# A change to a kernel

A Trainium2 kernel in raw Bass. Each change is traced through the code before it is run; then its result is given, and at the end why.

## The kernel

This version passes the check below. Parts that the changes do not touch are left out, as marked.

~~~python
from contextlib import ExitStack
import concourse.bass as bass
from concourse import mybir
F32 = mybir.dt.float32
F32R = mybir.dt.float32r
BF16 = mybir.dt.bfloat16
I32 = mybir.dt.int32
ALU = mybir.AluOpType
ACT = mybir.ActivationFunctionType
AX = mybir.AxisListType.X
P = 128
GROUP = 4
EPS = 1e-5
ATTN_EPS = 1e-6
CAP_FACTOR = 0.5
class Stream:
    def __init__(self, sem):
        self.sem, self.count, self.queue, self.seen = sem, 0, [], {}
    def _waits(self, after):
        need = {}
        for event in after:
            if event is not None:
                sem, value = event
                if self.seen.get(id(sem), 0) < value:
                    self.seen[id(sem)] = value
                    need[id(sem)] = (sem, value)
        for sem, value in need.values():
            self.queue.append(lambda eng, sem=sem, value=value: eng.wait_ge(sem, value))
    def do(self, instruction, *after):
        self._waits(after)
        self.count += 1
        self.queue.append(lambda eng: instruction(eng).then_inc(self.sem, 1))
        return self.sem, self.count
    def quiet(self, instruction, *after):
        self._waits(after)
        self.queue.append(instruction)
    def dma(self, ring, transfer, *after):
        sem, value, before = ring.next()
        self._waits((*after, before))
        self.queue.append(lambda eng: transfer(eng).then_inc(sem, 16))
        return sem, value
    def wait(self, *after):
        self._waits(after)
# ... lines 44 to 46 left out
class Ring:
    def __init__(self, sems):
        self.sems, self.values, self.used = sems, [0] * len(sems), 0
    def next(self):
        i = self.used % len(self.sems)
        before = (self.sems[i], self.values[i]) if self.values[i] else None
# ... lines 53 to 55 left out
    def all(self):
        return [(s, v) for s, v in zip(self.sems, self.values) if v]
def build(nc, x_in, ln1_w, ln1_b, wq, bq, wk, bk, wv, bv, wo, bo, ln2_w, ln2_b,
          fc_w, fc_b, proj_w, proj_b, w_switch, b_switch, w1, b1, w2, b2, out):
    B, N, D = x_in.shape
    T = B * N
    NT = T // P
    NG = NT // GROUP
    KD = D // P
    HEADS = 16
    HD = D // HEADS
    HID = fc_w.shape[1]
    KM = HID // P
    E = b_switch.shape[0]
    CAP = int(CAP_FACTOR * T / E)
    SLOTS = E * CAP
    ST = CAP // P
    EH = w1.shape[2]
    KE = EH // P
    ROW = 2 * D + 2
    ID_COL, SC_COL = 2 * D, 2 * D + 1
    GT = GROUP * P
    NOWHERE = 1 << 16
    assert KD == 2 and HEADS * HD == D and KE % 2 == 0 and ST == 2
    x_rows = x_in.rearrange("b n d -> (b n) d")
    out_rows = out.rearrange("b n d -> (b n) d")
    slots_dram = [nc.dram_tensor(f"slots{i}", [SLOTS, ROW], F32).ap() for i in range(2)]
    mid_rows = nc.dram_tensor("mid_rows", [T, D], F32).ap()
    with ExitStack() as ctx:
        def sem(name):
            return ctx.enter_context(nc.semaphore(name))
        def ring(name, n):
            return Ring([sem(f"{name}{i}") for i in range(n)])
        pe, dve, act, pool, sp = (Stream(sem(f"s_{n}")) for n in ("pe", "dve", "act", "pool", "sp"))
        rings = []
# ... lines 91 to 93 left out
        r_const = new_ring("d_const", 8)
        r_weight = new_ring("d_weight", 4)
        r_x = new_ring("d_x", 8)
        r_rows = new_ring("d_rows", 4)
        r_store = new_ring("d_store", 8)
        r_scatter = new_ring("d_scatter", 12)
        r_final = new_ring("d_final", 4)
        def tile(stack, name, shape, dt=F32):
            return stack.enter_context(nc.sbuf_tensor(name, shape, dt))
        bank = [ctx.enter_context(nc.psum_tensor(f"bank{i}", [P, 512], F32)) for i in range(8)]
        ident = tile(ctx, "ident", [P, P])
        upto = tile(ctx, "upto", [P, P], BF16)
        ones_bf = tile(ctx, "ones_bf", [P, P], BF16)
# ... lines 107 to 115 stand in the diff
        cols = tile(ctx, "cols", [P, col_rows])
        C_FCB = E * KE
# ... lines 118 to 126 stand in the diff
        down_w = [tile(ctx, f"down_w{i}", [P, KM, D], F32R) for i in range(2)]
        def f32(ap):
            return ap.bitcast(F32)
        def product(dst, left, right, first, last, *after, signal=True):
            (lh, ll), (rh, rl) = left, right
            pe.quiet(lambda e: e.matmul(dst, lh, rh, start=first, stop=False, skip_group_check=True), *after)
            pe.quiet(lambda e: e.matmul(dst, lh, rl, start=False, stop=False, skip_group_check=True))
            go = pe.do if signal else pe.quiet
            return go(lambda e: e.matmul(dst, ll, rh, start=False, stop=last, skip_group_check=True))
        def add_bias(dst, rows, first, *after):
            pe.quiet(lambda e: e.matmul(dst, ones_two[:, 0:P], rows, start=first, stop=False,
                                        skip_group_check=True), *after)
        def turn(dst, src, *after, start=True, stop=True, signal=True):
# ... lines 140 to 258 stand in the diff
                            dst[:, i], feat[:, k], switch_w[:, k], start=k == 0, stop=False,
# ... lines 260 to 335 stand in the diff
            def allocate(self, stack, name):
                self.slot_rows = [tile(stack, f"{name}_slots{i}", [P, ST, ROW]) for i in range(3)]
                self.xt = tile(stack, f"{name}_xt", [P, KD, CAP])
                self.xts = [[tile(stack, f"{name}_xt{b}{i}", [P, KD, CAP], F32R) for i in range(2)] for b in range(2)]
# ... lines 340 to 348 stand in the diff
                b = sp.dma(r_weight, lambda e: e.dma_start(r2[:], w2[e_].rearrange("(k p) n -> p k n", p=P)), *after)
                return a, b
            def split_weights(self, e_, got, *after):
                (h1, l1), (h2, l2) = self.w1s[e_ % 2], self.w2s[e_ % 2]
                r1, r2 = self.raw1, self.raw2
                e = dve.do(lambda e: e.tensor_copy(h1[:], r1[:]), got[0], *after)
                a = dve.do(lambda e: e.tensor_tensor(l1[:], r1[:], f32(h1[:]), ALU.subtract), e)
# ... lines 356 to 371 stand in the diff
                        buf[:], slots[x * CAP:(x + 1) * CAP, :].rearrange("(s p) r -> p s r", p=P)),
                        *arrived, *fin_read.get(x - 3, ()))
                fin_read = {}
                def turn_rows(x):
                    buf = self.slot_rows[x % 3]
# ... lines 377 to 381 left out
                    src = dst[:].rearrange("p (k c) -> p k c", k=KD)
# ... lines 383 to 412 left out
                h_read, h_lo, down_done = {}, {}, {}
                def down(x, j):
                    u = x * pairs + j
                    dst = bank[2 + x % 2]
                    hi, lo = self.w2s[x % 2]
# ... lines 418 to 424 stand in the diff
                        for s in range(ST):
                            e = product(dst[:, s * D:(s + 1) * D],
                                        (hh[:, i, s * P:(s + 1) * P], hl[:, i, s * P:(s + 1) * P]),
                                        (hi[:, m], lo[:, m]), False, m == KE - 1, h_lo[u],
# ... lines 429 to 432 left out
                def finish(x, e_y):
                    dst, buf = bank[2 + x % 2], self.slot_rows[x % 3]
# ... lines 435 to 450 left out
                for u in range(E * pairs + lag):
                    x, j = divmod(u, pairs)
                    if x < E:
                        if j == 0 and x + 1 < E:
                            got = self.load_weights(x + 1, *split[x])
# ... lines 456 to 461 stand in the diff
                        if pj == pairs - 1:
                            if px + 3 < E:
                                load_rows(px + 3)
                    if x < E and j == lag - 1 and x + 1 < E:
                        split[x + 1] = self.split_weights(x + 1, got, down_done.get((x - 1) * pairs + pairs - 1),
# ... lines 467 to 524 stand in the diff
            z = many("z_", 6, [P, D])
            zn = many("zn_", 2, [P, D])
            stz = many("stz_", 3, [P, 10])
            stn = many("stn_", 3, [P, 10])
# ... lines 529 to 540 left out
            xa = many("xa_", 3, [P, D])
# ... lines 542 to 547 left out
            B_TURN, B_QK, B_V, B_ACC, B_S, B_UP, B_DOWN = 0, 1, 2, 3, 4, 5, 6
            ev = {}
            def got(*key):
                return ev.get(key)
            last_read = {i: None for i in range(8)}
# ... lines 553 to 559 stand in the diff
            def stat_x(n):
                st = stz[n % 3]
                e = dve.do(lambda e: e.bn_stats(st[:, 0:6], x1[n % 9][:]), got("x1", n), got("z", n - 3))
                rstd(st, e, ("stz", n))
            def norm_z(n):
                st, s2 = stz[n % 3], stn[n % 3]
# ... lines 566 to 570 left out
            def norm_zn(n):
                st = stn[n % 3]
# ... lines 573 to 612 left out
                ev["feat", n] = last_read[B_QK] = dve.do(lambda e: e.scalar_tensor_tensor(
                    out=feats[n % 2][:], in0=bank[B_QK][:], scalar=0.0, in1=soft[0][:], op0=ALU.max, op1=ALU.add),
                    ev["soft", n], got("pk", n - 2), got("pkp", n - 2))
# ... lines 616 to 692 left out
                e = ev["xa", n] = last_read[B_V] = dve.do(lambda e: e.tensor_tensor(
                    xa[n % 3][:], bank[B_V][:, 0:D], z[n % 6][:], ALU.add), ev["wo", n], got("xr", n - 3),
                    got("hn", n - 3))
# ... lines 696 to 751 left out
                    ev["x2", n] = last_read[B_DOWN + t // 2] = dve.do(lambda e, n=n, src=src: e.tensor_tensor(
                        rb.row(n)[:, D:2 * D], src, xr[n % 12][:], ALU.add), ev["down", g * KM + KM - 1],
                        ev["xr", n], *rb.place_free(n))
# ... lines 755 to 758 left out
            for s in range(NT + 24):
# ... lines 760 to 780 left out
                on(2, feat)
                on(3, scale_scores)
                gp, jp = divmod(s - 11, GROUP)
                if 0 <= gp < NG:
# ... lines 785 to 792 stand in the diff
                if fc:
                    up_mid(g, 2 * j + 1)
                    down_mid(g, 2 * j)
                on(4, low_o)
                for first in (15, 16):
# ... lines 798 to 813 stand in the diff
        with ExitStack() as phase:
            ex_b = Experts(weight_buffers(phase, "b"))
            ex_b.allocate(phase, "xb")
            got0 = ex_b.load_weights(0)
            ex_b.run(slots_dram[1], out_rows, ex_b.split_weights(0, got0), done_mid, done_mid)
        sp.wait(*[v for r in rings for v in r.all()])
        block = ctx.enter_context(nc.Block())
        @block.sync
        def _(eng):
            sp.play(eng)
        @block.gpsimd
        def _(eng):
            pool.play(eng)
        @block.scalar
        def _(eng):
# ... lines 829 to 840 left out
def kernel(**inputs):
# ... lines 842 to 847 left out
    for name in _INS:
        a = _np.ascontiguousarray(inputs[name])
        arrays[f"in_{name}_dram"] = a
        args.append(nc.dram_tensor(f"in_{name}_dram", a.shape, _mybir.dt.from_np(a.dtype), kind="ExternalInput").ap())
    for i, (shape, dtype) in enumerate(_OUTS):
        dt = _mybir.dt.from_np(_np.dtype(dtype))
        args.append(nc.dram_tensor(f"out_{i}_dram", shape, dt, kind="ExternalOutput").ap())
# ... lines 855 to 857 left out
~~~

## The check

Each version is built for the chip and then run in the instruction-level simulator with its race detector on. The run must end, and the outputs must be finite and agree with the reference within bounds. A version can fail by a data race, a semaphore race, a deadlock, NaN or inf, wrong values, a read of memory that it has not written, or a refusal by the build. The simulator fills memory that was never written with NaN and refuses most reads of bytes that still belong to an earlier tile.

## Change 1, to the kernel above

~~~diff
--- before.py
+++ after.py
@@ -107,9 +107,8 @@
         ones_row = tile(ctx, "ones_row", [1, P])
         ones_two = tile(ctx, "ones_two", [2, P], F32R)
         token_id = tile(ctx, "token_id", [P, NT], I32)
-        expert_i = tile(ctx, "expert_i", [P, 2, GROUP, E], I32)
-        expert_f = tile(ctx, "expert_f", [P, 2, GROUP, E])
-        slot_base, first_wins = expert_f[:, 0], expert_f[:, 1]
+        expert_i = tile(ctx, "expert_i", [P, GROUP, E], I32)
+        first_wins = tile(ctx, "first_wins", [P, GROUP, E])
         switch_w = tile(ctx, "switch_w", [P, KD, E])
         switch_b = tile(ctx, "switch_b", [1, E])
         col_rows = E * KE + KM + 4 * KD
@@ -118,9 +117,17 @@
         C_LN = C_FCB + KM
         BO, PB = 3 * D, 4 * D
         bias_rows = tile(ctx, "bias_rows", [2, 5 * D], F32R)
+        b2_rows = tile(ctx, "b2_rows", [2, E * D], F32R)
         seen_sum = tile(ctx, "seen_sum", [P, 2, E], BF16)
-        minus_half = tile(ctx, "minus_half", [P, 1])
+        minus_half = tile(ctx, "minus_half", [P, GROUP])
         e_mh = pool.do(lambda e: e.memset(minus_half[:], -0.5))
+        BIAS = 2 * D
+        with ExitStack() as once:
+            col_src = tile(once, "col_src", [col_rows, P])
+            bias_raw = tile(once, "bias_raw", [2, (5 + E) * D])
+            bias_high = [tile(once, f"bias_high{i}", [2, BIAS], F32R) for i in range(2)]
+            low_row = tile(once, "low_row", [2, 1])
+            blank = tile(once, "blank", [P, ROW])
         qkv_w = [tile(ctx, f"qkv_w{i}", [P, KD, 3 * D], F32R) for i in range(2)]
         o_w = [tile(ctx, f"o_w{i}", [P, KD, D], F32R) for i in range(2)]
         up_w = [tile(ctx, f"up_w{i}", [P, KD, HID], F32R) for i in range(2)]
@@ -140,119 +147,115 @@
             go = pe.do if signal else pe.quiet
             return go(lambda e: e.matmul(dst, src, ident[:], is_transpose=True, start=start, stop=stop,
                                          skip_group_check=True), *after)
-        with ExitStack() as once:
-            raw = tile(once, "raw", [P, KM * D])
-            raw2 = tile(once, "raw2", [P, KM * D])
-            col_src = tile(once, "col_src", [col_rows, P])
-            bias_raw = tile(once, "bias_raw", [1, 5 * D])
-            bias_low = tile(once, "bias_low", [1, 5 * D], F32R)
-            blank = tile(once, "blank", [P, ROW])
-            e_ident0 = pool.do(lambda e: e.memset(ident[:], 0.0))
-            e_upto0 = pool.do(lambda e: e.memset(upto[:], 1.0))
-            e_ident = pool.do(lambda e: e.affine_select(
-                out=ident[:], in_=ident[:], compare_op=ALU.not_equal, fill=1.0, base=0,
-                pattern=[[-1, P]], channel_multiplier=1), e_ident0)
-            e_upto = pool.do(lambda e: e.affine_select(
-                out=upto[:], in_=upto[:], compare_op=ALU.is_ge, fill=0.0, base=0,
-                pattern=[[1, P]], channel_multiplier=-1), e_upto0)
-            e_blank0 = pool.do(lambda e: e.memset(blank[:], 0.0))
-            e_blank = pool.do(lambda e: e.memset(blank[:, ID_COL:ID_COL + 1].bitcast(I32), NOWHERE), e_blank0)
-            e_ids = pool.do(lambda e: e.iota(token_id[:], pattern=[[P, NT]], base=0, channel_multiplier=1))
-            pool.do(lambda e: e.iota(expert_i[:, 0], pattern=[[0, GROUP], [CAP, E]], base=0, channel_multiplier=0))
-            e_iota = pool.do(lambda e: e.iota(expert_i[:, 1], pattern=[[0, GROUP], [-1, E]], base=E,
-                                              channel_multiplier=0))
-            e_ones = dve.do(lambda e: e.memset(ones_bf[:], 1.0))
-            dve.do(lambda e: e.memset(ones_row[:], 1.0))
-            dve.do(lambda e: e.memset(f32(ones_two[:]), 1.0))
-            dve.do(lambda e: e.memset(seen_sum[:], 0.0))
-            e_consts = dve.do(lambda e: e.tensor_copy(expert_f[:], expert_i[:]), e_iota)
-            e_blank_rows = [sp.dma(r_store, lambda e, s=s: e.dma_start(
-                s.rearrange("(c p) r -> p c r", p=P),
-                blank[:].unsqueeze(1).broadcast_to([P, SLOTS // P, ROW])), e_blank) for s in slots_dram]
+        e_ident0 = pool.do(lambda e: e.memset(ident[:], 0.0))
+        e_upto0 = pool.do(lambda e: e.memset(upto[:], 1.0))
+        e_blank0 = pool.do(lambda e: e.memset(blank[:], 0.0))
+        e_ident = pool.do(lambda e: e.affine_select(
+            out=ident[:], in_=ident[:], compare_op=ALU.not_equal, fill=1.0, base=0,
+            pattern=[[-1, P]], channel_multiplier=1), e_ident0)
+        e_upto = pool.do(lambda e: e.affine_select(
+            out=upto[:], in_=upto[:], compare_op=ALU.is_ge, fill=0.0, base=0,
+            pattern=[[1, P]], channel_multiplier=-1), e_upto0)
+        e_blank = pool.do(lambda e: e.memset(blank[:, ID_COL:ID_COL + 1].bitcast(I32), NOWHERE), e_blank0)
+        e_ids = pool.do(lambda e: e.iota(token_id[:], pattern=[[P, NT]], base=0, channel_multiplier=1))
+        e_iota = pool.do(lambda e: e.iota(expert_i[:], pattern=[[0, GROUP], [-1, E]], base=E, channel_multiplier=0))
+        e_ones = dve.do(lambda e: e.memset(ones_bf[:], 1.0))
+        dve.do(lambda e: e.memset(ones_row[:], 1.0))
+        dve.do(lambda e: e.memset(f32(ones_two[:]), 1.0))
+        dve.do(lambda e: e.memset(seen_sum[:], 0.0))
+        e = dve.do(lambda e: e.memset(low_row[:], -1.0))
+        e_low_row = dve.do(lambda e: e.memset(low_row[0:1, :], 0.0), e)
+        e_consts = dve.do(lambda e: e.tensor_copy(first_wins[:], expert_i[:]), e_iota)
+        def load_constants():
+            nonlocal e_sw, e_sb
             e_sw = sp.dma(r_const, lambda e: e.dma_start(switch_w[:], w_switch.rearrange("(k p) e -> p k e", p=P)))
             e_sb = sp.dma(r_const, lambda e: e.dma_start(switch_b[:], b_switch.unsqueeze(0)))
             col_parts = [(b1.rearrange("e (m p) -> (e m) p", p=P), E * KE), (fc_b.rearrange("(m p) -> m p", p=P), KM)]
             col_parts += [(v.rearrange("(m p) -> m p", p=P), KD) for v in (ln1_w, ln1_b, ln2_w, ln2_b)]
-            e_cols, at = [], 0
+            at = 0
             for src, n in col_parts:
                 e_cols.append(sp.dma(r_const, lambda e, src=src, at=at, n=n: e.dma_start(col_src[at:at + n, :], src)))
                 at += n
-            e_brow = [sp.dma(r_const, lambda e, v=v, i=i: e.dma_start(bias_raw[:, i * D:(i + 1) * D], v.unsqueeze(0)))
-                      for i, v in enumerate((bq, bk, bv, bo, proj_b))]
-            e = turn(bank[0][:, 0:col_rows], col_src[:], e_ident, *e_cols) if col_rows == P else pe.do(
-                lambda e: e.matmul(bank[0][:, 0:col_rows], col_src[:], ident[0:col_rows, 0:col_rows],
-                                   is_transpose=True, start=True, stop=True), e_ident, *e_cols)
-            e_cols_t = dve.do(lambda e: e.tensor_copy(cols[:], bank[0][:, 0:col_rows]), e)
-            e = dve.do(lambda e: e.tensor_copy(bias_rows[0:1, :], bias_raw[:]), *e_brow)
-            e = dve.do(lambda e: e.tensor_tensor(bias_low[:], bias_raw[:], f32(bias_rows[0:1, :]), ALU.subtract), e)
-            e_bias = sp.dma(r_const, lambda e: e.dma_start(f32(bias_rows[1:2, :]), f32(bias_low[:])), e)
-            e_mid_w = []
-            raws = [raw, raw2]
-            free = [None, None]
-            loads = [
-                (qkv_w, [(wq, 0, D), (wk, D, D), (wv, 2 * D, D)], 3 * D, KD),
-                (o_w, [(wo, 0, D)], D, KD),
-                (up_w, [(fc_w, 0, HID)], HID, KD),
-                (down_w, [(proj_w, 0, D)], D, KM),
-            ]
-            for i, (dst, parts, width, k) in enumerate(loads):
-                buf = raws[i % 2][:, 0:k * width].rearrange("p (k n) -> p k n", k=k)
-                got = [sp.dma(r_weight, lambda e, w=w, c=c, n=n, buf=buf: e.dma_start(
-                    buf[:, :, c:c + n], w.rearrange("(k p) n -> p k n", p=P)), free[i % 2]) for w, c, n in parts]
-                e = act.do(lambda e, dst=dst, buf=buf: e.copy(dst[0][:], buf), *got)
-                free[i % 2] = pool.do(lambda e, dst=dst, buf=buf: e.tensor_tensor(
-                    dst[1][:], buf, f32(dst[0][:]), ALU.subtract), e)
-                e_mid_w.append(free[i % 2])
-        once_done = [e_cols_t, e_bias, *e_mid_w, *e_blank_rows, *((s.sem, s.count) for s in (dve, pool, act))]
+            parts = [(v.unsqueeze(0), i * D, D) for i, v in enumerate((bq, bk, bv, bo, proj_b))]
+            parts.append((b2.rearrange("e d -> (e d)").unsqueeze(0), 5 * D, E * D))
+            for v, c, n in parts:
+                e_brow.append(sp.dma(r_const, lambda e, v=v, c=c, n=n: e.dma_start(
+                    bias_raw[:, c:c + n], v.broadcast_to([2, n]))))
+        def use_constants():
+            e = pe.do(lambda e: e.matmul(bank[0][:, 0:col_rows], col_src[:], ident[0:col_rows, 0:col_rows],
+                                         is_transpose=True, start=True, stop=True), e_ident, *e_cols)
+            last = dve.do(lambda e: e.tensor_copy(cols[:], bank[0][:, 0:col_rows]), e)
+            done = [None, None]
+            for u, c in enumerate(range(0, (5 + E) * D, BIAS)):
+                n = min(BIAS, (5 + E) * D - c)
+                high = bias_high[u % 2][:, 0:n]
+                pieces = [(bias_rows, c, c, min(c + n, 5 * D)), (b2_rows, max(c, 5 * D) - 5 * D, max(c, 5 * D), c + n)]
+                e = dve.do(lambda e, c=c, n=n, high=high: e.tensor_copy(high, bias_raw[:, c:c + n]), *e_brow,
+                           done[u % 2])
+                for dst, d0, a, b in pieces:
+                    if a < b:
+                        done[u % 2] = dve.do(lambda e, dst=dst, d0=d0, a=a, b=b, c=c, high=high:
+                                             e.scalar_tensor_tensor(
+                                                 out=dst[:, d0:d0 + b - a], in0=f32(high[:, a - c:b - c]),
+                                                 scalar=low_row[:, 0:1], in1=bias_raw[:, a:b], op0=ALU.mult,
+                                                 op1=ALU.add), e, e_low_row)
+            return [last, *done]
+        e_sw = e_sb = None
+        e_cols, e_brow, e_blank_rows = [], [], []
+        def blank_slots(i):
+            e_blank_rows.append(sp.dma(r_store, lambda e: e.dma_start(
+                slots_dram[i].rearrange("(c p) r -> p c r", p=P),
+                blank[:].unsqueeze(1).broadcast_to([P, SLOTS // P, ROW])), e_blank))
         class Router:
-            def __init__(self, stack, name, depth, slots, passed, turn_bank, small_bank):
+            def __init__(self, stack, name, depth, slots, passed):
                 self.slots, self.passed, self.depth = slots, passed, depth
-                self.turn_bank, self.small_bank = turn_bank, small_bank
                 self.rows = [tile(stack, f"{name}_rows{i}", [P, ROW]) for i in range(depth)]
                 self.feat = [tile(stack, f"{name}_feat{i}", [P, KD, P]) for i in range(2 * GROUP)]
-                self.stat = [tile(stack, f"{name}_stat{i}", [P, 10]) for i in range(2 * GROUP)]
-                self.result = [tile(stack, f"{name}_pass{i}", [P, D]) for i in range(4)]
-                self.log = tile(stack, f"{name}_log", [P, GROUP, E])
+                self.stat = [tile(stack, f"{name}_stat{i}", [P, GROUP, 6]) for i in range(2)]
+                self.mean_var = [tile(stack, f"{name}_mv{i}", [P, GROUP, 2]) for i in range(2)]
+                self.rstd = [tile(stack, f"{name}_rstd{i}", [P, GROUP]) for i in range(2)]
+                self.result = [tile(stack, f"{name}_pass{i}", [P, D]) for i in range(GROUP)]
                 self.tmp = tile(stack, f"{name}_tmp", [P, GROUP, E])
-                self.hot = tile(stack, f"{name}_hot", [P, GROUP, E])
-                self.hot_bf = tile(stack, f"{name}_hotb", [P, GROUP, E], BF16)
-                self.ex = tile(stack, f"{name}_ex", [P, GROUP, E])
-                self.small = tile(stack, f"{name}_small", [P, 8, GROUP])
+                self.hot = [tile(stack, f"{name}_hot{i}", [P, GROUP, E], BF16) for i in range(2)]
+                self.ex = [tile(stack, f"{name}_ex{i}", [P, GROUP, E]) for i in range(2)]
+                self.recent = tile(stack, f"{name}_recent", [P, E])
+                self.best = [tile(stack, f"{name}_best{i}", [P, 2, GROUP]) for i in range(2)]
+                self.small = tile(stack, f"{name}_small", [P, 6, GROUP])
                 self.dest = [tile(stack, f"{name}_dest{i}", [P, GROUP], I32) for i in range(2)]
-                self.sent, self.stored = {}, {}
-                self.filled, self.std, self.norm, self.featd = {}, {}, {}, {}
+                self.sent, self.stored, self.norm, self.featd, self.logits_done = {}, {}, {}, {}, {}
+                self.hot_ready, self.exped, self.counted, self.chosen, self.dispatched = {}, {}, {}, {}, {}
                 self.row_free = {}
-                self.pass_free = {}
-                self.group_done = self.bank_read = None
-                self.group_logits = {}
-                self.recent = tile(stack, f"{name}_seen", [P, E])
+                self.seen_ready = self.scale_read = None
             def row(self, n):
                 return self.rows[n % self.depth]
             def place_free(self, n):
                 return self.row_free.get(n - self.depth, ())
-            def stats(self, n, ready):
-                st = self.stat[n % (2 * GROUP)]
-                x = self.row(n)[:, D:2 * D]
-                e = dve.do(lambda e: e.bn_stats(st[:, 0:6], x), ready, self.norm.get(n - 2 * GROUP))
-                e = dve.do(lambda e: e.bn_aggr(st[:, 6:8], st[:, 0:6]), e)
-                e = dve.do(lambda e: e.tensor_scalar(st[:, 7:8], st[:, 7:8], EPS, None, ALU.add), e)
-                self.std[n] = pool.do(lambda e: e.tensor_tensor(st[:, 8:9], st[:, 7:8], minus_half[:], ALU.pow), e)
-            def normed(self, n, bank_free):
-                st, row, feat = self.stat[n % (2 * GROUP)], self.row(n), self.feat[n % (2 * GROUP)]
+            def tiles(self, g):
+                return range(g * GROUP, (g + 1) * GROUP)
+            def stats(self, g, ready):
+                st, mv, rs = self.stat[g % 2], self.mean_var[g % 2], self.rstd[g % 2]
+                es = [dve.do(lambda e, i=i, n=n: e.bn_stats(st[:, i], self.row(n)[:, D:2 * D]), ready[n])
+                      for i, n in enumerate(self.tiles(g))]
+                es = [dve.do(lambda e, i=i: e.bn_aggr(mv[:, i], st[:, i]), es[i], self.norm.get((g - 1) * GROUP - 1))
+                      for i in range(GROUP)]
+                e = pool.do(lambda e: e.tensor_scalar(rs[:], mv[:, :, 1], EPS, None, ALU.add), *es,
+                            self.norm.get((g - 1) * GROUP - 1))
+                self.std = pool.do(lambda e: e.tensor_tensor(rs[:], rs[:], minus_half[:], ALU.pow), e)
+            def normed(self, n, dst, bank_free):
+                g, i = divmod(n, GROUP)
+                mv, rs, row, feat = self.mean_var[g % 2], self.rstd[g % 2], self.row(n), self.feat[n % (2 * GROUP)]
                 self.norm[n] = dve.do(lambda e: e.tensor_scalar(
-                    row[:, 0:D], row[:, D:2 * D], st[:, 6:7], st[:, 8:9], ALU.subtract, ALU.mult),
-                    self.std[n], *self.place_free(n))
-                dst = self.turn_bank
+                    row[:, 0:D], row[:, D:2 * D], mv[:, i, 0:1], rs[:, i:i + 1], ALU.subtract, ALU.mult),
+                    self.std, *self.place_free(n))
                 for k in range(KD):
                     e = turn(dst[:, k * P:(k + 1) * P], row[:, k * P:(k + 1) * P], self.norm[n], *bank_free,
                              signal=k == KD - 1)
                 self.featd[n] = act.do(lambda e: e.copy(feat[:], dst[:, 0:D].rearrange("p (k t) -> p k t", k=KD)),
-                                       e, self.group_logits.get(n // GROUP - 2) if n >= 2 * GROUP else None)
+                                       e, self.logits_done.get(g - 2))
                 return self.featd[n]
-            def logits(self, g, bank_free):
-                dst = self.small_bank[:, 0:GROUP * E].rearrange("p (t e) -> p t e", t=GROUP)
-                for i in range(GROUP):
-                    n = g * GROUP + i
+            def logits(self, g, dst, *bank_free):
+                self.dst = dst = dst[:, 0:GROUP * E].rearrange("p (t e) -> p t e", t=GROUP)
+                for i, n in enumerate(self.tiles(g)):
                     feat = self.feat[n % (2 * GROUP)]
                     for k in range(KD):
                         pe.quiet(lambda e, i=i, k=k, feat=feat: e.matmul(
@@ -260,76 +263,80 @@
                             skip_group_check=True), self.featd[n], *bank_free)
                     e = pe.do(lambda e, i=i: e.matmul(dst[:, i], ones_row[:], switch_b[:], start=False, stop=True,
                                                       skip_group_check=True))
-                self.group_logits[g] = e
+                self.logits_done[g] = e
             def choose(self, g):
-                src = self.small_bank[:, 0:GROUP * E].rearrange("p (t e) -> p t e", t=GROUP)
-                sm, wide = self.small, [P, GROUP, E]
-                e = dve.do(lambda e: e.tensor_copy(self.log[:], src), self.group_logits[g], self.group_done)
-                self.bank_read = e
-                e_max = dve.do(lambda e: e.tensor_reduce(sm[:, 0], self.log[:], AX, ALU.max), e)
+                src, best, wide = self.dst, self.best[g % 2], [P, GROUP, E]
+                hot, ex = self.hot[g % 2], self.ex[g % 2]
+                e_max = dve.do(lambda e: e.tensor_reduce(best[:, 0], src, AX, ALU.max), self.logits_done[g],
+                               self.dispatched.get(g - 2))
                 e = dve.do(lambda e: e.tensor_tensor(
-                    self.tmp[:], self.log[:], sm[:, 0].unsqueeze(2).broadcast_to(wide), ALU.is_ge), e_max)
-                e = dve.do(lambda e: e.tensor_tensor(self.tmp[:], self.tmp[:], first_wins, ALU.mult), e)
-                e = dve.do(lambda e: e.tensor_reduce(sm[:, 1], self.tmp[:], AX, ALU.max), e)
-                e = dve.do(lambda e: e.tensor_tensor(
-                    self.hot[:], first_wins, sm[:, 1].unsqueeze(2).broadcast_to(wide), ALU.is_equal), e)
-                self.hot_ready = dve.do(lambda e: e.tensor_copy(self.hot_bf[:], self.hot[:]), e)
-                self.shifted = dve.do(lambda e: e.tensor_tensor(
-                    self.log[:], self.log[:], sm[:, 0].unsqueeze(2).broadcast_to(wide), ALU.subtract), e)
-            def count(self, g):
-                dst = self.small_bank[:, 0:GROUP * E].rearrange("p (t e) -> p t e", t=GROUP)
-                self.exped = act.do(lambda e: e.activation(self.ex[:], self.log[:], ACT.Exp), self.shifted)
-                e_seen = self.seen_ready
+                    self.tmp[:], src, best[:, 0].unsqueeze(2).broadcast_to(wide), ALU.is_ge), e_max,
+                    self.dispatched.get(g - 1))
+                e_sub = dve.do(lambda e: e.tensor_tensor(
+                    ex[:], src, best[:, 0].unsqueeze(2).broadcast_to(wide), ALU.subtract), e_max)
+                e = dve.do(lambda e: e.tensor_tensor(self.tmp[:], self.tmp[:], first_wins[:], ALU.mult), e)
+                e = dve.do(lambda e: e.tensor_reduce(best[:, 1], self.tmp[:], AX, ALU.max), e)
+                self.hot_ready[g] = self.chosen[g] = dve.do(lambda e: e.tensor_tensor(
+                    hot[:], first_wins[:], best[:, 1].unsqueeze(2).broadcast_to(wide), ALU.is_equal), e)
+                self.shifted = e_sub
+                return e_sub
+            def soften(self, g):
+                ex = self.ex[g % 2]
+                self.exped[g] = act.do(lambda e: e.activation(ex[:], ex[:], ACT.Exp), self.shifted)
+            def count(self, g, dst, *bank_free):
+                self.cdst = dst = dst[:, 0:GROUP * E].rearrange("p (t e) -> p t e", t=GROUP)
+                hot = self.hot[g % 2]
                 for i in range(GROUP):
-                    pe.quiet(lambda e, i=i: e.matmul(dst[:, i], upto[:], self.hot_bf[:, i], start=True, stop=False,
-                                                     skip_group_check=True), self.hot_ready, self.bank_read)
+                    pe.quiet(lambda e, i=i: e.matmul(dst[:, i], upto[:], hot[:, i], start=True, stop=False,
+                                                     skip_group_check=True), self.hot_ready[g], *bank_free)
                     for j in range(i):
-                        pe.quiet(lambda e, i=i, j=j: e.matmul(dst[:, i], ones_bf[:], self.hot_bf[:, j], start=False,
+                        pe.quiet(lambda e, i=i, j=j: e.matmul(dst[:, i], ones_bf[:], hot[:, j], start=False,
                                                               stop=False, skip_group_check=True))
-                    e = pe.do(lambda e, i=i, g=g: e.matmul(dst[:, i], ones_bf[:], seen_sum[:, g % 2], start=False,
-                                                           stop=True, skip_group_check=True), e_seen)
-                self.counted = e
-            def dispatch(self, g):
-                src = self.small_bank[:, 0:GROUP * E].rearrange("p (t e) -> p t e", t=GROUP)
-                sm, dest = self.small, self.dest[g % 2]
-                e = dve.do(lambda e: e.tensor_tensor(self.tmp[:], src, self.hot[:], ALU.mult), self.counted)
-                self.bank_read = e
-                e1 = dve.do(lambda e: e.tensor_reduce(sm[:, 2], self.tmp[:], AX, ALU.add), e)
-                e = dve.do(lambda e: e.tensor_tensor(self.tmp[:], slot_base, self.hot[:], ALU.mult), e1)
-                e2 = dve.do(lambda e: e.tensor_reduce(sm[:, 3], self.tmp[:], AX, ALU.add), e)
-                e = dve.do(lambda e: e.tensor_scalar(sm[:, 4], sm[:, 2], float(CAP), float(NOWHERE), ALU.is_gt,
-                                                     ALU.mult), e1)
-                e = dve.do(lambda e: e.scalar_tensor_tensor(out=sm[:, 3], in0=sm[:, 2], scalar=-1.0, in1=sm[:, 3],
-                                                            op0=ALU.add, op1=ALU.add), e2)
-                e_dest = dve.do(lambda e: e.tensor_tensor(dest[:], sm[:, 3], sm[:, 4], ALU.add), e,
-                                *[self.sent.get(n) for n in range((g - 2) * GROUP, (g - 1) * GROUP)])
+                    e = pe.do(lambda e, i=i: e.matmul(dst[:, i], ones_bf[:], seen_sum[:, g % 2], start=False,
+                                                      stop=True, skip_group_check=True), self.seen_ready)
+                self.counted[g] = e
                 if g + 1 < NG:
                     e = dve.do(lambda e: e.tensor_reduce(
-                        self.recent[:], self.hot[:].rearrange("p t e -> p e t"), AX, ALU.add), e_dest)
-                    self.seen_ready = dve.do(lambda e, g=g: e.tensor_tensor(
-                        seen_sum[:, (g + 1) % 2], self.recent[:], seen_sum[:, g % 2], ALU.add), e)
-                e = dve.do(lambda e: e.tensor_reduce(sm[:, 5], self.ex[:], AX, ALU.add), self.exped)
-                e = dve.do(lambda e: e.reciprocal(sm[:, 6], sm[:, 5]), e)
-                e = dve.do(lambda e: e.reciprocal(sm[:, 7], sm[:, 6]), e)
+                        self.recent[:], hot[:].rearrange("p t e -> p e t"), AX, ALU.add), self.seen_ready)
+                    self.seen_ready = dve.do(lambda e: e.tensor_tensor(
+                        seen_sum[:, (g + 1) % 2], self.recent[:], seen_sum[:, g % 2], ALU.add), e,
+                        self.counted.get(g - 1))
+            def dispatch(self, g):
+                src, sm, dest, best = self.cdst, self.small, self.dest[g % 2], self.best[g % 2]
+                hot, ex = self.hot[g % 2], self.ex[g % 2]
+                e_read = dve.do(lambda e: e.tensor_tensor(self.tmp[:], src, hot[:], ALU.mult), self.counted[g],
+                                self.chosen[g])
+                e_s = dve.do(lambda e: e.tensor_reduce(sm[:, 3], ex[:], AX, ALU.add), self.exped[g],
+                             self.dispatched.get(g - 1), self.scale_read)
+                e1 = dve.do(lambda e: e.tensor_reduce(sm[:, 0], self.tmp[:], AX, ALU.add), e_read)
+                e_s = dve.do(lambda e: e.reciprocal(sm[:, 4], sm[:, 3]), e_s)
+                e2 = dve.do(lambda e: e.tensor_scalar(sm[:, 1], sm[:, 0], float(CAP), float(NOWHERE), ALU.is_gt,
+                                                      ALU.mult), e1)
+                e3 = dve.do(lambda e: e.scalar_tensor_tensor(out=sm[:, 2], in0=best[:, 1], scalar=float(-CAP),
+                                                             in1=sm[:, 0], op0=ALU.mult, op1=ALU.add), e1)
+                e_s = dve.do(lambda e: e.reciprocal(sm[:, 5], sm[:, 4]), e_s)
+                e_dest = dve.do(lambda e: e.scalar_tensor_tensor(
+                    out=dest[:], in0=sm[:, 2], scalar=float(CAP * E - 1), in1=sm[:, 1], op0=ALU.add, op1=ALU.add),
+                    e2, e3, *[self.sent.get(n) for n in self.tiles(g - 2)])
                 e_scale = dve.do(lambda e: e.scalar_tensor_tensor(
-                    out=sm[:, 5], in0=sm[:, 6], scalar=0.5, in1=sm[:, 7], op0=ALU.mult, op1=ALU.mult), e)
-                for i in range(GROUP):
-                    n = g * GROUP + i
-                    row, res = self.row(n), self.result[n % 4]
-                    ea = dve.do(lambda e, i=i, row=row: e.tensor_copy(row[:, SC_COL:SC_COL + 1], sm[:, 5, i:i + 1]),
-                                e_scale)
-                    eb = dve.do(lambda e, n=n, row=row: e.tensor_copy(
+                    out=sm[:, 3], in0=sm[:, 4], scalar=0.5, in1=sm[:, 5], op0=ALU.mult, op1=ALU.mult), e_s)
+                for i, n in enumerate(self.tiles(g)):
+                    row, res = self.row(n), self.result[i]
+                    ea = act.do(lambda e, n=n, row=row: e.copy(
                         row[:, ID_COL:ID_COL + 1].bitcast(I32), token_id[:, n:n + 1]), *self.place_free(n))
-                    self.sent[n] = pool.dma(r_scatter, lambda e, i=i, row=row, dest=dest: e.indirect_dma_start(
+                    eb = act.do(lambda e, i=i, row=row: e.copy(row[:, SC_COL:SC_COL + 1], sm[:, 3, i:i + 1]), e_scale)
+                    self.sent[n] = pool.dma(r_scatter, lambda e, i=i, row=row: e.indirect_dma_start(
                         self.slots, bass.IndirectOffsetOnAxis(ap=dest[:, i:i + 1], axis=0), row[:], None,
                         bounds_check=SLOTS - 1, oob_is_err=False), ea, eb, e_dest, self.norm[n], *e_blank_rows)
                     ec = dve.do(lambda e, i=i, row=row, res=res: e.scalar_tensor_tensor(
-                        out=res[:], in0=row[:, 0:D], scalar=sm[:, 5, i:i + 1], in1=row[:, D:2 * D], op0=ALU.mult,
-                        op1=ALU.add), e_scale, self.stored.get(n - 4))
+                        out=res[:], in0=row[:, 0:D], scalar=sm[:, 3, i:i + 1], in1=row[:, D:2 * D], op0=ALU.mult,
+                        op1=ALU.add), e_scale, self.stored.get(n - GROUP))
                     self.stored[n] = sp.dma(r_store, lambda e, n=n, res=res: e.dma_start(
                         self.passed[n * P:(n + 1) * P, :], res[:]), ec)
                     self.row_free[n] = (self.sent[n], ec)
-                self.group_done = ec
+                self.dispatched[g] = ec
+                self.scale_read = eb
+                return e_read
         class Experts:
             def __init__(self, bufs):
                 self.raw1, self.raw2, self.w1s, self.w2s = bufs
@@ -340,9 +347,6 @@
                 self.h = [tile(stack, f"{name}_h{i}", [P, 2, CAP]) for i in range(2)]
                 self.hs = [[tile(stack, f"{name}_h{b}{i}", [P, 2, CAP], F32R) for i in range(2)] for b in range(4)]
                 self.fin = [tile(stack, f"{name}_fin{i}", [P, D]) for i in range(4)]
-                self.b2_raw = tile(stack, f"{name}_b2raw", [1, E * D])
-                self.b2_low = tile(stack, f"{name}_b2low", [1, E * D], F32R)
-                self.b2_rows = tile(stack, f"{name}_b2rows", [2, E * D], F32R)
             def load_weights(self, e_, *after):
                 r1, r2 = self.raw1, self.raw2
                 a = sp.dma(r_weight, lambda e: e.dma_start(r1[:], w1[e_].rearrange("(k p) n -> p k n", p=P)), *after)
@@ -356,16 +360,10 @@
                 e = act.do(lambda e: e.copy(h2[:], r2[:]), got[1], *after)
                 b = pool.do(lambda e: e.tensor_tensor(l2[:], r2[:], f32(h2[:]), ALU.subtract), e)
                 return a, b
-            def run(self, slots, target, first_split, arrived, passed):
+            def run(self, slots, target, first_split, arrived, passed, between=None):
                 split = {0: first_split}
                 got_rows, xt_ready = {}, {}
                 proj_done, fin_sent = {}, {}
-                e = sp.dma(r_const, lambda e: e.dma_start(self.b2_raw[:], b2.rearrange("e d -> (e d)").unsqueeze(0)),
-                           *arrived)
-                e = dve.do(lambda e: e.tensor_copy(self.b2_rows[0:1, :], self.b2_raw[:]), e, *arrived)
-                e = dve.do(lambda e: e.tensor_tensor(self.b2_low[:], self.b2_raw[:], f32(self.b2_rows[0:1, :]),
-                                                     ALU.subtract), e)
-                e_b2 = sp.dma(r_const, lambda e: e.dma_start(f32(self.b2_rows[1:2, :]), f32(self.b2_low[:])), e)
                 def load_rows(x):
                     buf = self.slot_rows[x % 3]
                     got_rows[x] = sp.dma(r_rows, lambda e: e.dma_start(
@@ -418,7 +416,7 @@
                     hh, hl = self.hs[u % 4]
                     if j == 0:
                         for s in range(ST):
-                            add_bias(dst[:, s * D:(s + 1) * D], self.b2_rows[:, x * D:(x + 1) * D], s == 0, e_b2,
+                            add_bias(dst[:, s * D:(s + 1) * D], b2_rows[:, x * D:(x + 1) * D], s == 0,
                                      *fin_read.get(x - 2, ()))
                     for i in range(2):
                         m = 2 * j + i
@@ -456,6 +454,8 @@
                         up(x, j)
                         if j == 2 and x + 1 < E:
                             turn_rows(x + 1)
+                        if j == 3 and between:
+                            between(x)
                     if u >= lag:
                         px, pj = divmod(u - lag, pairs)
                         down(px, pj)
@@ -467,58 +467,95 @@
                                                           up_done.get(x - 1))
                 return [v for v in fin_sent.values()] + [(s.sem, s.count) for s in (pe, dve, act)]
         def weight_buffers(stack, name):
-            return (tile(stack, f"{name}_raw1", [P, KD, EH]), tile(stack, f"{name}_raw2", [P, KE, D]),
-                    [[tile(stack, f"{name}_w1{b}{i}", [P, KD, EH], F32R) for i in range(2)] for b in range(2)],
-                    [[tile(stack, f"{name}_w2{b}{i}", [P, KE, D], F32R) for i in range(2)] for b in range(2)])
+            raw = [tile(stack, f"{name}_raw{w}", [P, *shape]) for w, shape in enumerate(((KD, EH), (KE, D)))]
+            even, odd = ([[tile(stack, f"{name}_w{b}{w}{i}", [P, *shape], F32R) for i in range(2)]
+                          for w, shape in enumerate(((KD, EH), (KE, D)))] for b in range(2))
+            return (*raw, [even[0], odd[0]], [even[1], odd[1]])
+        def so_far(streams=(pe, dve, act, pool)):
+            return [(s.sem, s.count) for s in streams]
         def everything():
-            return [(s.sem, s.count) for s in (pe, dve, act, pool)] + [v for r in rings for v in r.all()]
+            return so_far() + [v for r in rings for v in r.all()]
         with ExitStack() as phase:
             ex_a = Experts(weight_buffers(phase, "a"))
-            with ExitStack() as routing:
-                for s in (dve, act, pool, sp, pe):
-                    s.wait(*once_done)
-                ra = Router(routing, "ra", 8, slots_dram[0], mid_rows, bank[5], bank[6])
-                ra.seen_ready = e_consts
-                dve.wait(e_mh, e_ids, e_consts)
-                pool.wait(e_mh)
-                pe.wait(e_sw, e_sb, e_upto, e_ones, e_consts)
-                loaded = {}
-                def load_x(n):
-                    row = ra.row(n)
-                    loaded[n] = sp.dma(r_x, lambda e: e.dma_start(row[:, D:2 * D], x_rows[n * P:(n + 1) * P, :]),
-                                       *ra.place_free(n))
-                for n in range(2 * GROUP):
-                    load_x(n)
-                got0 = ex_a.load_weights(0)
-                ready = None
-                for g in range(NG):
-                    tiles = range(g * GROUP, (g + 1) * GROUP)
-                    for n in tiles:
-                        ra.stats(n, loaded[n])
-                    if g == 0:
-                        split0 = ex_a.split_weights(0, got0)
-                    for n in tiles:
-                        ready = ra.normed(n, (ready,))
-                    ra.logits(g, (ra.bank_read,))
-                    ra.choose(g)
-                    ra.count(g)
-                    ra.dispatch(g)
-                    for n in tiles:
-                        if n + 2 * GROUP < NT:
-                            load_x(n + 2 * GROUP)
-                arrived = everything()
-            for s in (dve, act, pool, sp, pe):
-                s.wait(*arrived)
-            with ExitStack() as work:
-                ex_a.allocate(work, "xa")
-                ex_a.run(slots_dram[0], mid_rows, split0, arrived, arrived)
-                done_a = everything()
+            ex_a.allocate(phase, "xa")
+            piece_raw = tile(phase, "piece_raw", [P, KM * D])
+        with ExitStack() as phase:
+            for w, shape in enumerate(((KD, EH), (KE, D))):
+                tile(phase, f"below_raw{w}", [P, *shape])
+                tile(phase, f"below_high{w}", [P, *shape])
+                tile(phase, f"below_low{w}", [P, *shape])
+            ra = Router(phase, "ra", 6 * GROUP, slots_dram[0], mid_rows)
+        ra.seen_ready = e_consts
+        loaded = {}
+        def load_x(n):
+            row = ra.row(n)
+            loaded[n] = sp.dma(r_x, lambda e: e.dma_start(row[:, D:2 * D], x_rows[n * P:(n + 1) * P, :]),
+                               *ra.place_free(n))
+        ra_bufs_free = []
+        for n in range(GROUP):
+            load_x(n)
+        load_constants()
+        for n in range(GROUP, 5 * GROUP):
+            load_x(n)
+        blank_slots(0)
+        got0 = ex_a.load_weights(0)
+        bank_free = [None] * 8
+        for g in range(NG + 3):
+            if 2 <= g < NG + 2:
+                ra.logits(g - 2, bank[6], bank_free[6])
+            if g < NG:
+                ra.stats(g, loaded)
+            if g == 0:
+                constants_used = use_constants()
+                pe.wait(e_upto, e_ones, e_consts, e_mh)
+                act.wait(e_ids)
+                pe.wait(e_sw, e_sb)
+                bank_free[0] = constants_used[0]
+            if g == 1:
+                split0 = ex_a.split_weights(0, got0)
+            if g >= 3:
+                bank_free[7] = ra.dispatch(g - 3)
+                for n in ra.tiles(g + 2):
+                    if n < NT:
+                        load_x(n)
+            if 1 <= g <= NG:
+                for n in ra.tiles(g - 1):
+                    bank_free[n % 4] = ra.normed(n, bank[n % 4], (bank_free[n % 4],))
+            if 2 <= g < NG + 2:
+                bank_free[6] = ra.choose(g - 2)
+                ra.soften(g - 2)
+                ra.count(g - 2, bank[7], bank_free[7])
+        blank_slots(1)
+        arrived = everything()
+        for s in (dve, act, pool, pe, sp):
+            s.wait(*arrived)
+        loads = [
+            (qkv_w, [(wq, 0, D), (wk, D, D), (wv, 2 * D, D)], 3 * D, KD),
+            (o_w, [(wo, 0, D)], D, KD),
+            (up_w, [(fc_w, 0, HID)], HID, KD),
+            (down_w, [(proj_w, 0, D)], D, KM),
+        ]
+        piece_free = None
+        def middle_weights(x):
+            nonlocal piece_free, piece_got
+            if 1 <= x <= len(loads):
+                dst, parts, width, k = loads[x - 1]
+                buf = piece_raw[:, 0:k * width].rearrange("p (k n) -> p k n", k=k)
+                e = act.do(lambda e: e.copy(dst[0][:], buf), *piece_got)
+                piece_free = pool.do(lambda e: e.tensor_tensor(dst[1][:], buf, f32(dst[0][:]), ALU.subtract), e)
+            if x < len(loads):
+                dst, parts, width, k = loads[x]
+                buf = piece_raw[:, 0:k * width].rearrange("p (k n) -> p k n", k=k)
+                piece_got = [sp.dma(r_weight, lambda e, w=w, c=c, n=n, buf=buf: e.dma_start(
+                    buf[:, :, c:c + n], w.rearrange("(k p) n -> p k n", p=P)), piece_free) for w, c, n in parts]
+        piece_got = []
+        ex_a.run(slots_dram[0], mid_rows, split0, arrived, arrived, middle_weights)
+        done_a = everything()
         for s in (dve, act, pool, sp, pe):
             s.wait(*done_a)
         with ExitStack() as mid:
-            rb = Router(mid, "rb", 8, slots_dram[1], out_rows, bank[0], bank[4])
-            e_zero = dve.do(lambda e: e.memset(seen_sum[:, 0], 0.0))
-            rb.seen_ready = e_zero
+            rb = Router(mid, "rb", 8, slots_dram[1], out_rows)
+            rb.seen_ready = dve.do(lambda e: e.memset(seen_sum[:, 0], 0.0))
             def many(name, n, shape, dt=F32):
                 return [tile(mid, f"{name}{i}", shape, dt) for i in range(n)]
             x1 = many("x1_", 9, [P, D])
@@ -553,7 +590,7 @@
             def rstd(st, e, key):
                 e = dve.do(lambda e: e.bn_aggr(st[:, 6:8], st[:, 0:6]), e)
                 e = dve.do(lambda e: e.tensor_scalar(st[:, 7:8], st[:, 7:8], EPS, None, ALU.add), e)
-                ev[key] = pool.do(lambda e: e.tensor_tensor(st[:, 8:9], st[:, 7:8], minus_half[:], ALU.pow), e)
+                ev[key] = pool.do(lambda e: e.tensor_tensor(st[:, 8:9], st[:, 7:8], minus_half[:, 0:1], ALU.pow), e)
             def load(n):
                 ev["x1", n] = sp.dma(r_x, lambda e: e.dma_start(x1[n % 9][:], mid_rows[n * P:(n + 1) * P, :]),
                                      got("xr", n - 9), got("z", n - 9))
@@ -785,8 +822,8 @@
                     down_mid(gp, 2 * jp + 1)
                 if when(14, s, GROUP):
                     x2((s - 14) // GROUP)
-                    for n in range(s - 14, s - 14 + GROUP):
-                        rb.stats(n, ev["x2", n])
+                    g2 = (s - 14) // GROUP
+                    rb.stats(g2, {n: ev["x2", n] for n in rb.tiles(g2)})
                 on(4, attended)
                 on(1, norm_z)
                 on(0, stat_x)
@@ -798,16 +835,14 @@
                     if when(first, s, GROUP):
                         n0 = s - first + 2 * (first - 15)
                         for n in (n0, n0 + 1):
-                            last_read[B_TURN] = rb.normed(n, (last_read[B_TURN],))
+                            last_read[B_TURN] = rb.normed(n, bank[B_TURN], (last_read[B_TURN],))
                 if when(17, s, GROUP):
-                    rb.logits((s - 17) // GROUP, (last_read[B_S],))
-                    rb.choose((s - 17) // GROUP)
-                    last_read[B_S] = rb.bank_read
+                    rb.logits((s - 17) // GROUP, bank[B_S], last_read[B_S])
+                    last_read[B_S] = rb.choose((s - 17) // GROUP)
+                    rb.soften((s - 17) // GROUP)
                 if when(18, s, GROUP):
-                    rb.bank_read = last_read[B_S]
-                    rb.count((s - 18) // GROUP)
-                    rb.dispatch((s - 18) // GROUP)
-                    last_read[B_S] = rb.bank_read
+                    rb.count((s - 18) // GROUP, bank[B_S], last_read[B_S])
+                    last_read[B_S] = rb.dispatch((s - 18) // GROUP)
             done_mid = everything()
         for s in (dve, act, pool, sp, pe):
             s.wait(*done_mid)
~~~

### Trace

1. Hunks in order.
   - Constants: `expert_f` becomes `first_wins`, `b2_rows` is new, `minus_half` is widened. The `once` tiles are allocated and released before `qkv_w`.
   - Setup: `load_constants`, `use_constants` (bank 0, `bias_high`, `low_row`) and `blank_slots` replace the old block. The middle-weight loads leave it.
   - Router: statistics per group, `hot`, `ex` and `best` doubled, banks passed as arguments. The `seen_sum` update moves from `dispatch` to `count`. Row tags are written by ACT.
   - Experts: private b2 tiles go, `between` is called at `j == 3`.
   - Phases: `ex_a` is allocated, released and overlaid by `below_*` and `ra` (24 rows). The first routing loop is pipelined over banks 0–3, 6 and 7. `middle_weights` loads through `piece_raw`.
   - Mid phase: calls adapted to the new signatures.

2. `once` overlay. Its bytes lie under the tiles allocated next, `qkv_w` onward. Could a weight write land while `blank` or `bias_raw` is still read? The weights are written only from `middle_weights`, inside `ex_a.run`. Before that, `s.wait(*arrived)` runs on all five streams, and `arrived = everything()` comes after `blank_slots(1)`, so the store ring is included. Closed.

3. Bias split. `low_row` is -1, then row 0 becomes 0 after a wait on `e`. Row 0 gives `0*high + raw` and row 1 gives `raw - high`. `bias_high[u % 2]` is reused only after `done[u % 2]`, and the lambdas bind `c`, `n` and `high` as defaults. `bias_rows` and `b2_rows` are first used after `arrived`. Sound.

4. `below_*` against `weight_buffers`. Order in the first phase: raw0, raw1, then even w1 pair, even w2 pair, odd. The `below_*` tiles have one raw, high and low for each of the two shapes, the same total as both raws and the even set. So `ra` starts at the odd set. `load_weights(0)` and `split_weights(0)` touch only raws and even buffers. Odd buffers, `slot_rows` and `piece_raw` are first written after `arrived`. No overlap in time.

5. Rows and loop. Tiles 0–19 are loaded first. At g=3, `dispatch(0)` runs and tiles 20–23 load into slots 20–23. At g=4 tiles 24–27 reuse slots 0–3 behind `row_free`, which `dispatch(0)` set. A middle trip follows the same pattern, and the last trips g=NG..NG+2 only drain. No wait cycle appears.

6. Statistics. `stats(g)` overwrites `self.std` before `normed` for group g-1 uses it; the later Pool count also covers the earlier one. `mean_var` waits for the norm of the last tile of g-2. `bn_aggr` reads of `stat[g%2]` precede a Pool operation that later DVE work waits for. Ordered.

7. PSUM. `choose` returns `e_sub`, the last DVE read of bank 6, and the next `logits` waits for it. `count` in bank 7 waits for `e_read`. Each count column finishes its accumulation before the next `start=True`. Banks 0–3 are released by ACT's `featd`. These close.

8. The moved `seen_sum` update. In `dispatch` the old reduce of `self.hot` waited for `e_dest`, which came after every write of `hot`. Now it is `e.tensor_reduce(self.recent[:], hot[:]...)` with only `self.seen_ready`. What does that event cover? In `count(0)` it is `e_consts`; in `count(g)` it is the update made by `count(g-1)`.

9. Trace it at loop g=2 in the first routing phase: `choose(0)` ends on DVE with `self.hot_ready[g] = self.chosen[g] = dve.do(... hot[:] ... is_equal), e)`. That instruction waited for the reduce into `best[:, 1]`, so `seen` for DVE's own semaphore is one below the count `hot` will produce. `soften` queues only on ACT. `count` gives `hot_ready[g]` to PE alone. DVE's next instruction is the `recent` reduce; its event value is older, so `_waits` queues nothing.

10. Does queue order suffice? The Trainium skill's VectorE page says the DRAIN does not make a same-engine read-after-write safe, and reports stale data for adjacent DVE instructions with no semaphore. A held instruction needs differing start quadrants; all operands start at partition 0. So the reduce reads `hot[0]` while its write is unordered with it. It recurs for every group with g + 1 < NG in this loop. Everywhere else in the printed Router such a read carries a wait, such as `self.chosen[g]` in `dispatch`. Nothing closes this one: a data race on `hot`.

11. `seen_sum` itself: the write to slot (g+1)%2 waits for `counted[g-1]`, the last PE reader of that slot, and for `e`. That part is fine.

12. `middle_weights`. Streams hold lambdas until the block plays them. `lambda e: e.copy(dst[0][:], buf)` and the Pool subtraction bind neither `dst` nor `buf`. Does a later line of the same call rebind them? Yes: `dst, parts, width, k = loads[x]` and the second `buf = ...`, for x = 1, 2, 3.

13. By hand: x=0 loads the qkv pieces. At x=1 the lambdas play with `o_w`, so qkv data go there. x=2 plays with `up_w`, x=3 with `down_w`, and x=4 with `down_w` again, as no rebinding occurs. `qkv_w` is never written by this path. Shapes agree within each call, so the build does not object.

14. The mid phase would then multiply by `qkv_w` bytes left from the `once` staging tiles or never written, and `o_w` and `up_w` hold wrong data. This is certain, but later than step 9: it needs the first expert run to start.

15. Mid phase: `rb.choose` comes at s=17 and `rb.count` at 18, with other DVE work between them. No further fault is needed there. A space total cannot be formed, since HID and EH are not printed.

16. Ranking. Two faults hold on every schedule. The unordered read of `hot` is met first, in the first routing loop at g=2. The late-bound weight copies come afterwards and would show as unwritten reads, NaN or wrong values. The forecast is a data race on `hot` between two adjacent DVE instructions; the remaining doubt is which fault is reported first.

Verdict before the run: it fails with a data race (chance of passing: 3 in 100).

### Result

The version failed with a data race.

~~~text
RaceCondition: Single-core race (core 0)
READ(ra_hot0) without proper synchronization with prior op WRITE(ra_hot0) which is DVE instruction #63, but this READ is only synchronized with DVE instructions through #62.
Prior Instruction I-3795 : DVE TensorTensor wait:S[s_dve]>=62 out=[dt.bfloat16@ra_hot0_set:[[32, 128], [1, 32]]] in=[dt.float32@first_wins_set:[[32, 128], [1, 32]], dt.float32@ra_best0_set+4:[[8, 128], [1, 4], [0, 8]]] op=AluOpType.is_equal  update:S[s_dve]++1
Current Instruction I-3796 : DVE TensorReduce out=[dt.float32@ra_recent_set:[[8, 128], [1, 8]]] in=[dt.bfloat16@ra_hot0_set:[[32, 128], [1, 8], [8, 4]]] op=AluOpType.add axis=AxisListType.X  update:S[s_dve]++1
~~~

## Trying a fix

Steps 8 to 10 found it: I-3795 writes `ra_hot0` as DVE instruction #63, and the adjacent I-3796 reads it, synchronized only through #62. The reduce needs `self.hot_ready[g]`. Steps 12 and 13 name a second fault, the unbound `dst` and `buf`; both are mended.

~~~diff
--- before.py
+++ after.py
@@ -298,5 +298,6 @@
                 if g + 1 < NG:
                     e = dve.do(lambda e: e.tensor_reduce(
-                        self.recent[:], hot[:].rearrange("p t e -> p e t"), AX, ALU.add), self.seen_ready)
+                        self.recent[:], hot[:].rearrange("p t e -> p e t"), AX, ALU.add), self.seen_ready,
+                        self.hot_ready[g])
                     self.seen_ready = dve.do(lambda e: e.tensor_tensor(
                         seen_sum[:, (g + 1) % 2], self.recent[:], seen_sum[:, g % 2], ALU.add), e,
@@ -542,6 +543,7 @@
                 dst, parts, width, k = loads[x - 1]
                 buf = piece_raw[:, 0:k * width].rearrange("p (k n) -> p k n", k=k)
-                e = act.do(lambda e: e.copy(dst[0][:], buf), *piece_got)
-                piece_free = pool.do(lambda e: e.tensor_tensor(dst[1][:], buf, f32(dst[0][:]), ALU.subtract), e)
+                e = act.do(lambda e, dst=dst, buf=buf: e.copy(dst[0][:], buf), *piece_got)
+                piece_free = pool.do(lambda e, dst=dst, buf=buf: e.tensor_tensor(
+                    dst[1][:], buf, f32(dst[0][:]), ALU.subtract), e)
             if x < len(loads):
                 dst, parts, width, k = loads[x]
~~~

DVE now waits for the count that writing `hot` produces, an earlier instruction of its own queue, so no wait cycle can arise. The default arguments fix each middle weight's destination and staging view at queue time, so all four weights are written. Neither edit adds a tile or an increment. The remaining risk is a fault in the later phases, which the race kept from running, or in a left-out line. Chance of passing: 82 in 100.

The patched version passed the check.

The run confirms that both edits together pass the check; neither was tested alone, and the patched version was not run on a chip. The added event cures the race: the reduce needs exactly that completion and waits for nothing later. The bound defaults give each copy its own weight tile and staging view. No part of the change is given up; only the start of the reduce before the write has completed is lost. No further place shows in the printed lines.

## Why change 1 failed

The deciding rule is that queue order on DVE does not order a same-engine read after a write. The Trainium skill's VectorE page agrees: its DRAIN does not make such a read safe, and the tail of a just-written tile, about the last 32 bf16 columns, was measured stale. `hot` holds 32 bf16 columns per partition, so a chip can be harmed too; this exact pair is not run there.

Before the change the reduce stood in `dispatch` behind `e_dest`, a later count on the same semaphore, which covered the write.

The trace in hindsight. The forecast was right: steps 8 to 10 decided it, and the message confirms them.

Steps 12 to 14 name a second fault, the late binding in `middle_weights`. The code supports it, but the failing run stopped at the race, so its effect was not seen.

Step 15's "other DVE work between" rests partly on left-out lines, since `on` and `when` are not printed. Work between does not by itself order the read; a wait in that work for a DVE count at or past the write of `hot` does, such as the wait of each `bn_aggr` in `rb.stats` for its `bn_stats`. The added wait covers that phase as well.

To carry over. When an instruction moves nearer to the producer of its operand on the same engine's queue, check that a wait at or before it still covers that producer's completion, by the producer's own event or by one ordered after it, because the wait that covered it at the old place does not move with it.
